# Final residual sum and layernorm tail: new split of chunk pairs over TensorE, GpSimd and VectorE, with variance, power, shift and normalisation per pair instead of per batch

A Trainium2 kernel in raw Bass, reviewed for correctness before it was run.

## The reference

~~~python
import numpy as np
import jax
import jax.numpy as jnp
def _softmax(x, axis=-1):
    return jax.nn.softmax(x, axis=axis)
def _gelu(x):
    return jax.nn.gelu(x, approximate=True)
def _silu(x):
    return jax.nn.silu(x)
def _sigmoid(x):
    return jax.nn.sigmoid(x)
def _layernorm(x, axis=-1, eps=1e-05):
    m = jnp.mean(x, axis=axis, keepdims=True)
    v = jnp.var(x, axis=axis, keepdims=True)
    return (x - m) / jnp.sqrt(v + eps)
def _scatter_add(tgt, idx, src, axis=0):
    return tgt.at[idx].add(src)
def _segment_sum(src, seg, n):
    return jax.ops.segment_sum(src, seg, n)
kernel_name = 'mk_seq_postln_d1_jaxref_r8_343fdb'
def setup_inputs(seed: int=0):
    np.random.seed(seed)
    _w = jnp.asarray
    def _L0_attn_setup():
        import jax, jax.numpy as jnp
        import numpy as np
        NUM_HEADS = 16
        HIDDEN = 128
        HEAD_DIM = HIDDEN // NUM_HEADS
        B, L = (2, 256)
        key = jax.random.key(seed)
        ks = jax.random.split(key, 5)
        scale = 1.0 / np.sqrt(HIDDEN)
        return {'x': jax.random.normal(ks[0], (B, L, HIDDEN), dtype=jnp.float32), 'Wq': jax.random.normal(ks[1], (HIDDEN, HIDDEN), dtype=jnp.float32) * scale, 'Wk': jax.random.normal(ks[2], (HIDDEN, HIDDEN), dtype=jnp.float32) * scale, 'Wv': jax.random.normal(ks[3], (HIDDEN, HIDDEN), dtype=jnp.float32) * scale, 'Wo': jax.random.normal(ks[4], (HIDDEN, HIDDEN), dtype=jnp.float32) * scale}
    _L0_attn_in = _L0_attn_setup()
    def _L0_ffn_setup():
        import jax, jax.numpy as jnp
        import numpy as np
        B, L, D = (2, 128, 128)
        HID, E, K = (256, 8, 2)
        key = jax.random.key(seed)
        ks = jax.random.split(key, 4)
        std = 0.02
        return {'x': jax.random.normal(ks[0], (B, L, D), dtype=jnp.float32), 'router_scale': jnp.ones((D,), dtype=jnp.float32), 'router_w': jax.random.normal(ks[1], (D, E), dtype=jnp.float32) * std, 'gating_w': jax.random.normal(ks[2], (E, 2, HID, D), dtype=jnp.float32) * std, 'linear_w': jax.random.normal(ks[3], (E, HID, D), dtype=jnp.float32) * std, 'per_expert_scale': jnp.ones((E,), dtype=jnp.float32)}
    _L0_ffn_in = _L0_ffn_setup()
    _d = {'L0_attn_x': _L0_attn_in['x'], 'L0_attn_Wq': _L0_attn_in['Wq'], 'L0_attn_Wk': _L0_attn_in['Wk'], 'L0_attn_Wv': _L0_attn_in['Wv'], 'L0_attn_Wo': _L0_attn_in['Wo'], 'L0_ffn_router_scale': _L0_ffn_in['router_scale'], 'L0_ffn_router_w': _L0_ffn_in['router_w'], 'L0_ffn_gating_w': _L0_ffn_in['gating_w'], 'L0_ffn_linear_w': _L0_ffn_in['linear_w'], 'L0_ffn_per_expert_scale': _L0_ffn_in['per_expert_scale']}
    _x0 = _d['L0_attn_x']
    _d['L0_attn_x'] = jax.random.normal(jax.random.fold_in(jax.random.key(seed), 1), (1, 2048, 128), dtype=_x0.dtype)
    del _x0
    return _d
def reference(L0_attn_x, L0_attn_Wq, L0_attn_Wk, L0_attn_Wv, L0_attn_Wo, L0_ffn_router_scale, L0_ffn_router_w, L0_ffn_gating_w, L0_ffn_linear_w, L0_ffn_per_expert_scale):
    def _L0_attn_ref(x, Wq, Wk, Wv, Wo):
        import jax, jax.numpy as jnp
        import numpy as np
        NUM_HEADS = 16
        HIDDEN = 128
        HEAD_DIM = HIDDEN // NUM_HEADS
        B, L = (2, 256)
        b, l, _ = x.shape
        q = (x @ Wq.T).reshape(b, l, NUM_HEADS, HEAD_DIM)
        k = (x @ Wk.T).reshape(b, l, NUM_HEADS, HEAD_DIM)
        v = (x @ Wv.T).reshape(b, l, NUM_HEADS, HEAD_DIM)
        q = jax.nn.elu(q) + 1.0
        k = jax.nn.elu(k) + 1.0
        kv = jnp.einsum('blhd,blhe->blhde', k, v)
        kv_cumsum = jnp.cumsum(kv, axis=1)
        k_cumsum = jnp.cumsum(k, axis=1)
        out = jnp.einsum('blhd,blhde->blhe', q, kv_cumsum)
        normalizer = jnp.clip(jnp.einsum('blhd,blhd->blh', q, k_cumsum), 1e-06, None)
        out = out / normalizer[..., None]
        out = out.reshape(b, l, HIDDEN)
        return out @ Wo.T
    def _L0_ffn_ref(x, router_scale, router_w, gating_w, linear_w, per_expert_scale):
        import jax, jax.numpy as jnp
        import numpy as np
        B, L, D = (2, 128, 128)
        HID, E, K = (256, 8, 2)
        d = x.shape[-1]
        var = jnp.mean(jnp.square(x), axis=-1, keepdims=True)
        r_in = x * jax.lax.rsqrt(var + 1e-06)
        r_in = r_in * jax.lax.rsqrt(jnp.array(d, dtype=r_in.dtype)) * router_scale
        logits = jnp.dot(r_in, router_w).astype(jnp.float32)
        probs = jax.nn.softmax(logits, axis=-1)
        _, top_k_idx = jax.lax.top_k(logits, K)
        indicator = jax.nn.one_hot(top_k_idx, probs.shape[-1], dtype=probs.dtype)
        gate_weights = indicator.sum(axis=-2) * probs
        renorm = jnp.sum(gate_weights, axis=-1, keepdims=True)
        renorm = jnp.where(renorm > 0.0, renorm, 1.0)
        weights = probs / renorm
        top_k_w = jnp.take_along_axis(weights, top_k_idx, axis=-1)
        combine = jnp.einsum('blke,blk->ble', indicator, top_k_w)
        combine = combine * per_expert_scale
        gate0 = jnp.einsum('bld,ehd->bleh', x, gating_w[:, 0])
        gate1 = jnp.einsum('bld,ehd->bleh', x, gating_w[:, 1])
        act = jax.nn.gelu(gate0) * gate1
        out = jnp.einsum('bleh,ehd,ble->bld', act, linear_w, combine)
        return out.astype(x.dtype)
    x = L0_attn_x
    x = _layernorm(x + _L0_attn_ref(x, L0_attn_Wq, L0_attn_Wk, L0_attn_Wv, L0_attn_Wo), axis=-1)
    x = _layernorm(x + _L0_ffn_ref(x, L0_ffn_router_scale, L0_ffn_router_w, L0_ffn_gating_w, L0_ffn_linear_w, L0_ffn_per_expert_scale), axis=-1)
    return x
_drawn_inputs = setup_inputs
def setup_inputs(seed=0):
    import zlib
    import numpy as np
    out = dict(_drawn_inputs(seed))
    spreads = {'L0_ffn_router_scale': (1.0, 0.6), 'L0_ffn_per_expert_scale': (1.0, 0.6)}
    factors = {'L0_attn_Wq': 3.459,
     'L0_ffn_router_w': 8.0,
     'L0_ffn_gating_w': 8.0,
     'L0_ffn_linear_w': 8.0}
    for name, (base, spread) in spreads.items():
        noise = np.random.default_rng([zlib.crc32(name.encode()), seed]).standard_normal(out[name].shape)
        drawn = base * np.exp(spread * noise) if base else spread * noise
        out[name] = jnp.asarray(drawn.astype(out[name].dtype))
    for name, factor in factors.items():
        out[name] = (out[name] * factor).astype(out[name].dtype)
    return out
~~~

## The kernel before

This version passed the check below.

Parts that the change does not touch are left out, as marked.

~~~python
from contextlib import ExitStack
import concourse.bass as bass
from concourse import mybir
from concourse.alu_op_type import AluOpType as ALU
F32 = mybir.dt.float32
F32R = mybir.dt.float32r
I32 = mybir.dt.int32
U32 = mybir.dt.uint32
ACT = mybir.ActivationFunctionType
AX = mybir.AxisListType
P = 128
D = 128
T = 2048
CHUNKS = T // P
GROUP = 4
GROUPS = CHUNKS // GROUP
PAIR = 2
PAIRS = CHUNKS // PAIR
PE_PAIRS = (2, 4, 6)
POOL_PAIRS = (1, 3, 5, 7)
V_CHUNK = CHUNKS - 2
BATCHES = ((0, 1), (1, 3), (3, 5), (5, 7), (7, 8))
H, HD = 16, 8
HE = HD + 1
KV = H * HE * HD
HEADS = [(0, 6), (6, 12), (12, 16)]
E, K, HID = 8, 2, 256
HB = HID // P
REGION = T + P
SPARE = E * REGION
BUFS = 8
FULL = T * K // P
TILES = FULL + E - 1
ROUNDS, REST = divmod(TILES, BUFS)
NSPARE = TILES - FULL
PADS = E + NSPARE
ROW = D + 2
LN_EPS, RMS_EPS, DEN_MIN = 1e-5, 1e-6, 1e-6
BELOW = -3.0e38
CONST = {}
_at = 0
for _name, _n in (("tri", P), ("stri", P), ("ident", P), ("ones", P), ("block", H * HE), ("desc", GROUP * E),
                  ("tok", K * GROUP), ("ebase", E), ("tile", TILES), ("half", GROUP), ("pad", PADS)):
    CONST[_name] = (_at, _at + _n)
    _at += _n
NCONST = _at
class Steps:
    def __init__(self, eng, sem):
        self.eng, self.sem, self.base, self.n = eng, sem, 0, 0
    def start(self, base):
        self.base, self.n = base, 0
    def ready(self, last=0):
        self.eng.wait_ge(self.sem, self.base + self.n - last)
    def did(self, ins):
        ins.then_inc(self.sem, 1)
        self.n += 1
    def chain(self, ins):
        self.did(ins)
        self.ready()
def build(nc, xT, x, wqkv, wo, rw, rscale, pes, gate_w, lin_w, consts, out):
    zbuf = nc.dram_tensor("zbuf", (SPARE + NSPARE * P, ROW), F32, kind="Internal").ap()
    both = nc.dram_tensor("both", (K * T + PADS * P, D), F32, kind="Internal").ap()
    with ExitStack() as ctx:
        def sb(name, shape, dt=F32):
            return ctx.enter_context(nc.sbuf_tensor(name, shape, dt))
        def bank(name, shape):
            return ctx.enter_context(nc.psum_tensor(name, shape, F32))
        def sem(name):
            return ctx.enter_context(nc.semaphore(name))
        C = sb("C", [P, NCONST])
        def const(name):
            a, b = CONST[name]
            return C[:, a:b]
# ... lines 74 to 119 left out
        R = {n: sb("r_" + n, [P, GROUP, E]) for n in names}
# ... lines 121 to 157 left out
        pl = sb("pl", [P, CHUNKS, K, D])
        s1, s2, res = pl[:, :, 0], pl[:, :, 1], pl[:, :, 0]
        fstat = sb("fstat", [P, CHUNKS, 6])
        fmv = sb("fmv", [P, CHUNKS, 2])
        fvar = sb("fvar", [P, CHUNKS])
        frs = sb("frs", [P, CHUNKS])
        fshift = sb("fshift", [P, CHUNKS])
        B = [bank(f"bank{i}", [P, 512]) for i in range(8)]
        qkv_ps = B[0]
# ... lines 167 to 171 left out
        y_ps, lg_ps = B[7][:, 0:D], B[7][:, 256:256 + GROUP * E]
        sum_ps = {g: B[i][:, 0:PAIR * D] for i, g in enumerate(PE_PAIRS)}
        gate_ps, zinT_ps, actT_ps, yout_ps = B[0:2], B[2:4], B[4:6], B[6:8]
        w_loaded = sem("w_loaded")
# ... lines 176 to 271 left out
        def wait_for_rows(eng, g):
            if not has_own(g):
                eng.wait_ge(scattered, 16 * (K * GROUP * (g - 1 if is_last(g) else g) + 1))
        def total_of(g):
            c = slice(PAIR * g, PAIR * g + PAIR)
            return sum_ps[g].rearrange("p (c d) -> p c d", d=D) if g in PE_PAIRS else s2[:, c, :]
        def exists(g, m):
            return not isinstance(g, int) or 0 <= GROUP * g + m < CHUNKS
        def groups(eng, step, start=lambda g: None):
            for m in range(-2, 2):
                step(0, m, None)
# ... lines 283 to 310 left out
        def _(sp):
# ... lines 312 to 327 left out
            def load(g):
                for j in range(GROUP):
                    n = GROUP * g + j
                    sp.wait_ge(qkv_done, n - GROUP + 1)
                    sp.dma_start(xTs[:, j, :], xT[:, bass.ds(n * P, P)]).then_inc(xT_loaded[j], 16)
                if not isinstance(g, int):
                    save_z(g - 2)
            load(1)
            for i in range(GROUP):
                e = slice(i * E // GROUP, (i + 1) * E // GROUP)
                sp.dma_start(w_g[:, e, :], gate_w.rearrange("p (e h) -> p e h", e=E)[:, e, :])\
                  .then_inc(wg_loaded[i], 16)
# ... lines 340 to 345 left out
            sp.wait_ge(pads_done, 1)
            end = sp.alloc_register("rows_end")
            for e in range(E):
                sp.reg_load(end, cnt_i[0:1, e:e + 1])
                at = sp.snap(end, min_val=0, max_val=SPARE - P)
                sp.dma_start(zbuf[bass.ds(at, P), :], pads[:, e, :]).then_inc(padded, 16)
            sp.dma_start(zbuf[SPARE:, :].rearrange("(b p) r -> p b r", p=P), pads[:, E:, :]).then_inc(padded, 16)
# ... lines 353 to 376 left out
            for b in range(BUFS):
                sp.wait_ge(placed[b], 16 * (ROUNDS + (b < REST)))
            for g in range(PAIRS):
                a = K * g * PAIR * P
                sp.dma_start(pl[:, g * PAIR:(g + 1) * PAIR, :, :].rearrange("p c k d -> p c (k d)"),
                             both[a:a + K * PAIR * P, :].rearrange("(c p k) d -> p c (k d)", p=P, k=K))\
                  .then_inc(pl_loaded[g], 16)
            for g in range(PAIRS):
                sp.wait_ge(res_done, PAIR * (g + 1) - (g == PAIRS - 1))
                if g == PAIRS - 1:
                    sp.wait_ge(res_v_done, 1)
                sp.dma_start(out[g * PAIR * P:(g + 1) * PAIR * P, :].rearrange("(c p) d -> p c d", p=P),
                             res[:, g * PAIR:(g + 1) * PAIR, :]).then_inc(stored, 16)
            sp.wait_ge(stored, 16 * PAIRS)
        @block.gpsimd
        def _(pool):
            pool.dma_start(w_r0[:, :], rw).then_inc(scattered, 16)
            pool.memset(v1[:, :, :], 1.0).then_inc(pool_set_up, 1)
            pool.memset(pads[:, :, :], 0.0).then_inc(pool_set_up, 1)
            pool.wait_ge(c_loaded, 16)
            pool.wait_ge(pool_set_up, 2)
            pool.tensor_copy(pads[:, :, D + 1].bitcast(I32), const("pad"))\
                .then_inc(pads_done, 1)
            def outer(g, m):
                n, s = GROUP * g + m, m % GROUP
                pool.wait_ge(phi_done, n + 1)
                after(pool, pre_done, 3 * (n - GROUP + 1))
                a = v1[:, s, :].rearrange("p (h e) -> p h e", e=HE).unsqueeze(3).to_broadcast([P, H, HE, HD])
                b = qk[:, s, D:2 * D].rearrange("p (h d) -> p h d", d=HD).unsqueeze(2).to_broadcast([P, H, HE, HD])
                pool.tensor_tensor(kv[:, s, :].rearrange("p (h e d) -> p h e d", e=HE, d=HD), a, b,
                                   ALU.mult).then_inc(kv_done, 1)
            def norm_pow(g):
                pool.wait_ge(vare_done, g + 1)
                pool.tensor_tensor(rstd[:, :], vare[:, :], const("half"), ALU.pow).then_inc(rstd_done, 1)
            def rms_pow(g):
                pool.wait_ge(zsqe_done, g + 1)
                pool.tensor_tensor(rrms[:, :], zsqe[:, :], const("half"), ALU.pow).then_inc(rrms_done, 1)
            def scatter(g, part=range(GROUP), of_rank=range(K)):
                pool.wait_ge(route_done, g + 1)
                for j in part:
                    pool.wait_ge(rows_done, GROUP * g + j + 1)
                    for r in of_rank:
                        c = r * GROUP + j
                        pool.indirect_dma_start(
                            zbuf, bass.IndirectOffsetOnAxis(ap=slot_of(g)[:, c:c + 1].bitcast(U32), axis=0),
                            rows_of(g)[:, j, r, :], None)\
                            .then_inc(scattered2 if has_own(g) else scattered, 16)
            def step(g, m, route):
                if route == 0:
                    if g >= 2:
                        scatter(g - 2, (0,))
                    norm_pow(g - 1)
                if route == 2:
                    rms_pow(g - 1)
                if exists(g, m + 2):
                    outer(g, m + 2)
                if route == 0 and g >= 2:
                    scatter(g - 2, (1,))
                if route == 2 and g >= 2:
                    scatter(g - 2, (2, 3))
            for m in range(-2, 2):
                step(0, m, None)
            for g in range(GROUPS):
                for m in range(2, 6):
                    step(g, m, m - 2 if g else None)
            last = GROUPS - 1
            norm_pow(last)
            scatter(last - 1, (0,), (0,))
            rms_pow(last)
            scatter(last - 1, (0,), (1,))
            scatter(last - 1, (1, 2, 3))
            scatter(last)
            def place(k, b):
                pool.wait_ge(yout_done, k + 1)
                pool.sem_inc(scatter_go, 1)
                pool.indirect_dma_start(
                    both, bass.IndirectOffsetOnAxis(ap=zin[:, b, D + 1:D + 2].bitcast(U32), axis=0),
                    yout[:, b, :], None).then_inc(placed[b], 16)
            with pool.Fori(0, ROUNDS) as i:
                for b in range(BUFS):
                    place(BUFS * i + b, b)
            for k in range(BUFS * ROUNDS, TILES):
                place(k, k % BUFS)
            def power(n):
                a, b = (PAIR * g for g in BATCHES[n])
                pool.wait_ge(fvar_done, n + 1)
                pool.tensor_tensor(frs[:, a:b], fvar[:, a:b], const("half")[:, 0:b - a], ALU.pow)\
                    .then_inc(frs_done, 1)
            def add(g):
                c = slice(PAIR * g, PAIR * g + PAIR)
                pool.wait_ge(pl_loaded[g], 16)
                pool.tensor_tensor(s1[:, c, :], pl[:, c, 0, :], pl[:, c, 1, :], ALU.add).then_inc(s1_done, 1)
            add(1)
            add(3)
            power(0)
            add(5)
            power(1)
            add(7)
            power(2)
            power(3)
            power(4)
        @block.tensor
        def _(pe):
            def project(g, m):
                n = GROUP * g + m
                pe.wait_ge(xT_loaded[m % GROUP], 16 * (g + m // GROUP + 1))
                after(pe, act_in, 3 * n)
                pe.matmul(qkv_ps[:, 0:3 * D], xTs[:, m % GROUP, :], w_qkv[:, :], start=True, stop=True)\
                  .then_inc(qkv_done, 1)
            def prefix(g, m):
                n, s = GROUP * g + m, m % GROUP
                pe.wait_ge(phi_done, n + 1)
                after(pe, oT_done, n - 1)
                pe.transpose(qT_ps, qk[:, s, 0:D], const("ident")).then_inc(qTp_done, 1)
                pe.wait_ge(kv_done, n + 1)
                for b, (h0, h1) in enumerate(HEADS):
                    after(pe, pre_used, 3 * (n - 1) + b + 1 if not isinstance(g, int) or n else 0)
                    c0, c1 = h0 * HE * HD, h1 * HE * HD
                    pe.matmul(pre_ps[b][:, 0:c1 - c0], const("tri"), kv[:, s, c0:c1], start=True, stop=True)\
                      .then_inc(pre_done, 1)
            def state(g, m):
                n, s = GROUP * g + m, m % GROUP
                pe.wait_ge(state_used, n + 1)
                pe.matmul(state_ps, qk[:, s, D:2 * D], v1[:, s, :], start=False, stop=False,
                          skip_group_check=True).then_inc(state_done, 1)
                pe.wait_ge(qT_done, n + 1)
                after(pe, inter_used, n)
                pe.matmul(inter_ps, qT[:, m % 2, :], state_m[:, m % 2, :], start=True, stop=True)\
                  .then_inc(inter_done, 1)
            def turn_o(g, m):
                n = GROUP * g + m
                pe.wait_ge(o_done, n + 1)
                pe.wait_ge(qT_done, n + 2 if exists(g, m + 1) else CHUNKS)
                pe.transpose(oT_ps, o[:, m % 2, :], const("ident")).then_inc(oTp_done, 1)
            def put_out(g, m):
                n = GROUP * g + m
                after(pe, y_used, n)
                pe.matmul(y_ps, const("ident"), xs[:, at(n), :].rearrange("p c d -> p (c d)"),
                          start=True, stop=False)
                pe.wait_ge(oT_done, n + 1)
                pe.matmul(y_ps, oT[:, m % 2, :], w_o[:, :], start=False, stop=True).then_inc(y_done, 1)
            def turn_z(g):
                pe.wait_ge(z_done, GROUP * g + GROUP)
                for i in range(GROUP):
                    t = pe.transpose(turn_ps[:, i * P:(i + 1) * P], zs[:, i, :], const("ident"))
                t.then_inc(zTp_done, 1)
            def logits(g):
# ... lines 524 to 527 left out
            def turn_last_z():
                pe.wait_ge(z_done, CHUNKS - GROUP // 2)
                for i in range(GROUP // 2):
                    t = pe.transpose(turn_ps[:, i * P:(i + 1) * P], zs[:, i, :], const("ident"))
                t.then_inc(zTp_done, 1)
                pe.wait_ge(v_z_done, GROUP // 2)
                pe.wait_ge(act_in, 3 * CHUNKS)
                for i in range(GROUP // 2, GROUP):
                    t = pe.transpose(qkv_ps[:, i * P:(i + 1) * P], zs[:, i, :], const("ident"))
                t.then_inc(zTp_done, 1)
            def last_logits():
# ... lines 539 to 543 left out
            def ranks(g):
                pe.wait_ge(ind_done, g + 1)
                flat = R["ind"][:, :, :].rearrange("p c e -> p (c e)")
                n = GROUP * E
                pe.matmul(rank_ps[:, 0:n], const("stri"), flat, start=True, stop=True).then_inc(rank_done, 1)
                pe.matmul(rank_ps[:, n:2 * n], const("ones"), flat, start=True, stop=True).then_inc(rank_done, 1)
            def clear_state():
                pe.wait_ge(c_loaded, 16)
# ... lines 552 to 555 left out
            def step(g, m, route):
                if route == 2:
# ... lines 558 to 571 left out
                    return
                first = isinstance(g, int) and g == 0 and m == 1
                if exists(g, m + 2) and not first:
                    project(g, m + 2)
                if isinstance(g, int) and g == 0 and m == -1:
                    clear_state()
                if exists(g, m - 1):
                    prefix(g, m - 1)
                if first:
                    project(g, m + 2)
                if exists(g, m - 2):
# ... lines 583 to 589 left out
                if exists(g, m - 2):
# ... lines 591 to 594 left out
                    put_out(g, m - 2)
                if route == 3 and not exists(g, m - 1):
                    ranks(g - 1)
            groups(pe, step)
# ... lines 599 to 607 left out
            def turn_in(k, b, rnd):
                pe.wait_ge(zin_loaded[b], 16 * (rnd + 1))
                pe.transpose(zinT_ps[b % 2][:, 0:P], zin[:, b, 0:D], const("ident")).then_inc(zinTp_done, 1)
            def gates(k, b, rnd):
                e = expert_of(b)
# ... lines 613 to 618 left out
                pe.matmul(g, zin_lo[:, b % 2, :], hi, start=False, stop=True).then_inc(gate_done, 1)
                if not isinstance(k, int) or k + 1 < TILES:
                    look_up(k + 1, b + 1)
            def output(k, b, rnd):
# ... lines 623 to 642 left out
            for g in PE_PAIRS:
                c = slice(PAIR * g, PAIR * g + PAIR)
                pe.matmul(sum_ps[g], const("ident"), zall[:, c, :].rearrange("p c d -> p (c d)"),
                          start=True, stop=False)
            for g in PE_PAIRS:
                c = slice(PAIR * g, PAIR * g + PAIR)
                pe.wait_ge(pl_loaded[g], 16)
                pe.matmul(sum_ps[g], const("ident"), pl[:, c, 0, :], start=False, stop=False)
                pe.matmul(sum_ps[g], const("ident"), pl[:, c, 1, :], start=False, stop=True).then_inc(sum_done, 1)
        @block.scalar
        def _(ac):
# ... lines 654 to 674 left out
            def copy_y(g, m, aside):
                n, s = GROUP * g + m, m % GROUP
                ac.wait_ge(y_done, n + 1)
                after(ac, negm_done, g + m // GROUP)
                ac.activation(y[:, GROUP if aside else s, :], y_ps, ACT.Identity, accum_out=ysum[:, s:s + 1]).then_inc(y_used, 1)
            def spread(g, chunks=range(GROUP)):
                ac.wait_ge(negm_done, g + 2 if is_last(g) and GROUP - 1 in chunks else g + 1)
                after(ac, y_moved, g)
                for i in chunks:
                    after(ac, ssq_done, GROUP * g + i)
                    ac.activation(junk[:, 0, :], y[:, i, :], ACT.Square, bias=negm[:, i:i + 1],
                                  accum_out=ssq[:, i:i + 1]).then_inc(ssq_done, 1)
            def normalise(g, chunks=range(GROUP)):
# ... lines 688 to 691 left out
                for i in chunks:
                    ac.activation(zs[:, i, :], y[:, i, :], ACT.Identity, bias=shift[:, i:i + 1],
                                  scale=rstd[:, i:i + 1]).then_inc(z_done, 1)
            def move_y(g):
                ac.wait_ge(z_done, GROUP * g + GROUP)
# ... lines 697 to 707 left out
            def copy_last_zT():
                for half, turned in enumerate((turn_ps, qkv_ps)):
                    chunks = slice(half * GROUP // 2, (half + 1) * GROUP // 2)
                    ac.wait_ge(zTp_done, GROUPS + half)
                    ac.copy(zT[:, chunks, :].rearrange("p c t -> p (c t)"),
                            turned[:, chunks.start * P:chunks.stop * P]).then_inc(zT_done, 1)
# ... lines 714 to 764 left out
                if exists(g, m - 2):
                    copy_y(g, m - 2, route == 0)
                if route == 2:
                    if is_last(g):
                        fill_rows(g - 1)
                    exp_logits(g - 1)
                    if is_last(g):
                        spread(g, (0, 1))
                if route == 3:
                    if is_last(g):
                        spread(g, (3,))
                    else:
                        fill_rows(g - 1)
                if isinstance(g, int) and g == 0 and m >= 2:
                    split_weights(m - 2)
            groups(ac, step)
            last = GROUPS - 1
            ahead = range(GROUP // 2)
            normalise(last, ahead)
            squares(last, ahead)
            copy_last_zT()
            copy_logits(last)
            exp_logits(last)
            ac.preload_act_table_set("gelu_apprx_tanh_and_others")
            fill_rows(last)
            def split_zin(k, b, rnd):
                ac.wait_ge(zinTp_done, k + 1)
                ac.copy(zin_hi[:, b % 2, :], zinT_ps[b % 2][:, 0:P]).then_inc(zin_hi_done, 1)
            def gelu_gate(k, b, rnd):
                ac.wait_ge(gate_done, k + 1)
                ac.activation(gelu[:, b % 2, :], gate_ps[b % 2][:, 0:HID], ACT.Gelu_apprx_tanh).then_inc(gelu_done, 1)
            def copy_actT(k, b, rnd):
                ac.wait_ge(actTp_done, k + 1)
                ac.copy(actT[:, b % 2, :, :].rearrange("p h t -> p (h t)"), actT_ps[b % 2][:, 0:HID])\
                  .then_inc(actT_done, 1)
            tiles(ac, (0, split_zin), (1, gelu_gate), (2, copy_actT))
            for n, (first, end) in enumerate(BATCHES):
                ac.wait_ge(fshift_done, n + 1)
                ac.wait_ge(frs_done, n + 1)
                for g in range(first, end):
                    for j in range(PAIR):
                        i = PAIR * g + j
                        if i != V_CHUNK:
                            ac.activation(res[:, i, :], total_of(g)[:, j, :], ACT.Identity, bias=fshift[:, i:i + 1],
                                          scale=frs[:, i:i + 1]).then_inc(res_done, 1)
        @block.vector
        def _(ve):
            st = Steps(ve, dve_steps)
            ve.memset(zero[:, :], 0.0).then_inc(set_up, 1)
            ve.wait_ge(c_loaded, 16)
            ve.tensor_copy(tok[:, :], const("tok")).then_inc(set_up, 1)
            ve.wait_ge(wr_loaded, 32)
            ve.wait_ge(scattered, 16)
            ve.wait_ge(z_saved, 16)
            ve.tensor_scalar(w_r[:, :], w_r0[:, :], w_rs[:, 0:1], None, ALU.mult).then_inc(set_up, 1)
            st.chain(ve.tensor_copy(base[:, 0, :], const("ebase")))
            lead = st.n
            def heads(t, n=H):
                return t.rearrange("p (h e) -> p h e", e=HE)
            def features(g, m):
                n, s = GROUP * g + m, m % GROUP
                ve.wait_ge(act_in, 3 * (n + 1))
                after(ve, state_done, n - GROUP + 1)
                after(ve, kv_done, n - GROUP + 1)
                ve.scalar_tensor_tensor(out=qk[:, s, :], in0=eqk[:, m % 2, :], scalar=1.0, in1=rqk[:, m % 2, :],
                                        op0=ALU.min, op1=ALU.add).then_inc(phi_done, 1)
            def mask_state(g, m):
                n = GROUP * g + m
                if isinstance(g, int) and n < 1:
                    ve.wait_ge(state_zero, 1)
                else:
                    ve.wait_ge(state_done, n)
                after(ve, inter_done, n - 1)
                ve.tensor_tensor(state_m[:, m % 2, :], state_ps, const("block"), ALU.mult).then_inc(state_used, 1)
            def attend(g, m, between):
                n, s = GROUP * g + m, m % GROUP
                q = qk[:, s, 0:D].rearrange("p (h d) -> p h d", d=HD)
                for b, (h0, h1) in enumerate(HEADS):
                    ve.wait_ge(pre_done, 3 * n + b + 1)
                    if b == 0:
                        after(ve, summed, n)
# ... lines 846 to 867 left out
                ve.wait_ge(inter_used, n + 1)
                ve.tensor_scalar(den[:, :], heads(num2[:, :])[:, :, HD], DEN_MIN, None, ALU.max).then_inc(den_done, 1)
                between(6)
                ve.wait_ge(den_done, n + 1)
# ... lines 872 to 882 left out
            def tt(out, a, b, op, last=0):
                st.ready(last)
                st.did(ve.tensor_tensor(out, a, b, op))
            def ts(out, a, s1, s2, op0, op1=None, last=0):
                st.ready(last)
                st.did(ve.tensor_scalar(out, a, s1, s2, op0) if op1 is None else
                       ve.tensor_scalar(out, a, s1, s2, op0, op1))
            def reduce(out, a, op, last=0):
                st.ready(last)
# ... lines 892 to 895 left out
            def copy(out, a, last=0):
                st.ready(last)
                st.did(ve.tensor_copy(out, a))
            desc = const("desc").rearrange("p (c e) -> p c e", e=E)
            A = {n: t[:, :, :] for n, t in R.items()} | {n: t[:, :] for n, t in R1.items()}
            rank_of, tot_of = rank[:, 0], rank[:, 1]
            def mean(g, a, b):
                ve.wait_ge(y_used, GROUP * g + b)
                ve.tensor_scalar(negm[:, a:b], ysum[:, a:b], -1.0 / D, None, ALU.mult).then_inc(negm_done, 1)
            def mean_and_variance(g, i):
                if i == 1:
                    mean(g, 0, GROUP)
                if i == 4:
                    ve.wait_ge(ssq_done, GROUP * g + GROUP)
                    ve.tensor_scalar(vare[:, :], ssq[:, :], 1.0 / D, LN_EPS, ALU.mult, ALU.add)\
                      .then_inc(vare_done, 1)
                if i == 8:
# ... lines 913 to 915 left out
            def choose(g, i):
                if i == 1:
# ... lines 918 to 920 left out
                    else:
                        ve.wait_ge(zsq_done, GROUP * g + GROUP)
                    ve.tensor_scalar(zsqe[:, :], zsq[:, :], D * RMS_EPS, None, ALU.add).then_inc(zsqe_done, 1)
                if i == 3:
                    ve.wait_ge(lgs_done, g + 1)
# ... lines 926 to 948 left out
            def weigh_and_place(g, i):
# ... lines 950 to 980 left out
                if i == 8:
# ... lines 982 to 987 left out
                    reduce(slot_f[:, :].rearrange("p (r c) -> p r c", c=GROUP), pos12[:, :, :, :], ALU.add, last=1)
                    ts(tok[:, :], tok[:, :], float(K * GROUP * P), None, ALU.add, last=1)
                    copy(base[:, 0, :], base[:, GROUP, :], last=1)
                    st.ready(2)
# ... lines 992 to 1000 left out
            def squares_behind():
                for i in behind:
# ... lines 1003 to 1005 left out
                    ve.scalar_tensor_tensor(out=junk[:, 0, :], in0=zs[:, i, :], scalar=1.0, in1=zs[:, i, :],
                                            op0=ALU.mult, op1=ALU.mult,
                                            accum_out=zsq[:, i:i + 1]).then_inc(v_zsq_done, 1)
            parts = (mean_and_variance, lambda g, i: None, choose, weigh_and_place)
            def step(g, m, route):
                def between(i):
                    if route == 2 and i == 5 and is_last(g):
                        mean(g, 0, GROUP - 1)
                    if route is not None:
                        parts[route](g - 1, i)
                if route == 0 and (not isinstance(g, int) or g > 1):
                    ve.wait_ge(route_done, g - 1)
                if exists(g, m - 1):
# ... lines 1019 to 1033 left out
            ROUTE_STEPS = 12 + 21
# ... lines 1035 to 1046 left out
            st.chain(ve.scalar_tensor_tensor(out=nt_f[:, :], in0=base[:, 0, :], scalar=float(P - 1),
                                             in1=const("ebase"), op0=ALU.add, op1=ALU.subtract))
            st.chain(ve.tensor_copy(nt_i[:, :], nt_f[:, :]))
            st.chain(ve.tensor_scalar(nt_s[:, :], nt_i[:, :], P.bit_length() - 1, None, ALU.arith_shift_right))
            st.chain(ve.tensor_copy(ntile[:, :], nt_s[:, :]))
            cum = ntile
# ... lines 1053 to 1061 left out
            st.ready()
            tt(pskip[:, :, :], past[:, :, :], skip[0:1, :].unsqueeze(1).to_broadcast([1, TILES, E]), ALU.mult)
            st.ready()
            st.chain(ve.tensor_reduce(te_f[:, :], past[:, :, :], AX.X, ALU.add))
            st.chain(ve.tensor_reduce(tr_f[:, :], pskip[:, :, :], AX.X, ALU.add))
            st.chain(ve.tensor_scalar(te_g[:, :], te_f[:, :], float(E - 1), None, ALU.min))
            st.chain(ve.tensor_copy(tile_e[:, :], te_g[:, :]))
            st.chain(ve.scalar_tensor_tensor(out=tr_g[:, :], in0=num_t, scalar=float(P), in1=tr_f[:, :],
                                             op0=ALU.mult, op1=ALU.add))
            ve.tensor_copy(tile_r[:, :], tr_g[:, :]).then_inc(table_done, 1)
            ve.wait_ge(table_done, 1)
            ve.wait_ge(w_hi_done, E)
            for e in range(E):
                ve.tensor_tensor(w_lo[:, e, :], w_g[:, e, :], w_hi[:, e, :].bitcast(F32),
                                 ALU.subtract).then_inc(w_lo_done, 1)
            def rest_zin(k, b, rnd):
                ve.wait_ge(zin_hi_done, k + 1)
                ve.tensor_tensor(zin_lo[:, b % 2, :], zinT_ps[b % 2][:, 0:P], zin_hi[:, b % 2, :].bitcast(F32),
                                 ALU.subtract).then_inc(zin_lo_done, 1)
            def activate(k, b, rnd):
                ve.wait_ge(gelu_done, k + 1)
                ve.scalar_tensor_tensor(out=act[:, b % 2, :], in0=gelu[:, b % 2, :], scalar=zin[:, b, D:D + 1],
                                        in1=gate_ps[b % 2][:, HID:2 * HID], op0=ALU.mult, op1=ALU.mult)\
                  .then_inc(act_done, 1)
            def take(k, b, rnd):
                ve.wait_ge(yp_done, k + 1)
                ve.tensor_copy(yout[:, b, :], yout_ps[b % 2][:, 0:D]).then_inc(yout_done, 1)
            tiles(ve, (0, rest_zin), (3, take), (1, activate))
            ve.wait_ge(z_saved, 16 * (GROUPS + 1))
            def total(g):
                c = slice(PAIR * g, PAIR * g + PAIR)
                if g in POOL_PAIRS:
                    ve.wait_ge(s1_done, POOL_PAIRS.index(g) + 1)
                else:
                    ve.wait_ge(pl_loaded[g], 16)
                    ve.tensor_tensor(s1[:, c, :], pl[:, c, 0, :], pl[:, c, 1, :], ALU.add).then_inc(s1v_done, 1)
                    ve.wait_ge(s1v_done, 1)
                ve.tensor_tensor(s2[:, c, :], s1[:, c, :], zall[:, c, :], ALU.add).then_inc(s2_done, 1)
            def statistics(g):
                if g in PE_PAIRS:
                    ve.wait_ge(sum_done, PE_PAIRS.index(g) + 1)
                else:
                    ve.wait_ge(s2_done, sum(h not in PE_PAIRS for h in range(g + 1)))
                for j in range(PAIR):
                    ve.bn_stats(fstat[:, PAIR * g + j, :], total_of(g)[:, j, :]).then_inc(fstat_done, 1)
            def aggregate(g):
                ve.wait_ge(fstat_done, PAIR * (g + 1))
                for i in range(PAIR * g, PAIR * g + PAIR):
                    ve.bn_aggr(fmv[:, i, :], fstat[:, i, :]).then_inc(fmv_done, 1)
            def variances(n):
                a, b = (PAIR * g for g in BATCHES[n])
                ve.wait_ge(fmv_done, b)
                ve.tensor_scalar(fvar[:, a:b], fmv[:, a:b, 1], LN_EPS, None, ALU.add).then_inc(fvar_done, 1)
            def shifts(n):
                a, b = (PAIR * g for g in BATCHES[n])
                ve.wait_ge(frs_done, n + 1)
                ve.scalar_tensor_tensor(out=fshift[:, a:b], in0=fmv[:, a:b, 0], scalar=-1.0, in1=frs[:, a:b],
                                        op0=ALU.mult, op1=ALU.mult).then_inc(fshift_done, 1)
            ends = [end for _, end in BATCHES]
            for g in range(PAIRS + 1):
                if g < PAIRS and g not in PE_PAIRS:
                    total(g)
                if g:
                    aggregate(g - 1)
                if g < PAIRS:
                    statistics(g)
                if g in ends:
                    variances(ends.index(g))
                if g - 1 in ends:
                    shifts(ends.index(g - 1))
            for n in range(len(ends)):
                if ends[n] + 1 > PAIRS:
                    shifts(n)
            ve.wait_ge(fshift_done, len(BATCHES))
            ve.tensor_scalar(res[:, V_CHUNK, :], s2[:, V_CHUNK, :], frs[:, V_CHUNK:V_CHUNK + 1],
                             fshift[:, V_CHUNK:V_CHUNK + 1], ALU.mult, ALU.add).then_inc(res_v_done, 1)
def constants():
    import numpy as np
    c = np.zeros((P, NCONST), np.float32)
    i = np.arange(P)
    def put(name, v):
        a, b = CONST[name]
        c[:, a:b] = v
    put("tri", i[:, None] <= i[None, :])
    put("stri", i[:, None] < i[None, :])
    put("ident", np.eye(P))
    put("ones", 1.0)
    put("block", (i[:, None] // HD) == (np.arange(H * HE)[None, :] // HE))
    put("desc", np.tile(E - np.arange(E), GROUP)[None, :])
    put("tok", K * i[:, None] + (np.arange(K)[:, None] + K * P * np.arange(GROUP)[None, :]).reshape(1, -1))
    put("ebase", (np.arange(E) * REGION)[None, :])
    put("tile", np.arange(TILES)[None, :])
    put("half", -0.5)
    put("pad", K * T + i[:, None] + P * np.arange(PADS)[None, :])
    return c
def kernel(**inputs):
    import numpy as np
    import concourse.bacc as bacc
    from concourse.bass_utils import run_bass_kernel_spmd
    a = {k: np.asarray(v) for k, v in inputs.items()}
    x = a["L0_attn_x"].reshape(T, D)
    wqkv = np.concatenate([a["L0_attn_Wq"].T, a["L0_attn_Wk"].T, a["L0_attn_Wv"].T], axis=1)
    arrays = {
        "xT": x.T,
        "x": x,
        "wqkv": wqkv,
        "wo": a["L0_attn_Wo"].T,
        "rw": a["L0_ffn_router_w"],
        "rscale": a["L0_ffn_router_scale"].reshape(D, 1),
        "pes": np.broadcast_to(a["L0_ffn_per_expert_scale"].reshape(1, E), (P, E)),
        "gate_w": a["L0_ffn_gating_w"].transpose(3, 0, 1, 2).reshape(D, E * 2 * HID),
# ... lines 1173 to 1177 left out
    args = [nc.dram_tensor("in_" + k, v.shape, F32, kind="ExternalInput").ap() for k, v in arrays.items()]
    out = nc.dram_tensor("out_0", (T, D), F32, kind="ExternalOutput").ap()
# ... lines 1180 to 1183 left out
~~~

## The change

The last stage adds the two expert outputs to the residual and applies the closing layernorm. The change gives pairs 3, 5 and 7 to TensorE, which sums them in PSUM, pairs 1, 2, 4 and 6 to GpSimd, and pair 0 to VectorE. The `BATCHES` table goes away: variance, power, shift and normalisation now run pair by pair in a software pipeline two pairs deep. The last pair is still split, with VectorE normalising chunk 14 and ScalarE chunk 15, so that the tail is short.

~~~diff
--- before.py
+++ after.py
@@ -15,12 +15,11 @@
 GROUP = 4
 GROUPS = CHUNKS // GROUP
 PAIR = 2
 PAIRS = CHUNKS // PAIR
-PE_PAIRS = (2, 4, 6)
-POOL_PAIRS = (1, 3, 5, 7)
+PE_PAIRS = (3, 5, 7)
+POOL_PAIRS = (1, 2, 4, 6)
 V_CHUNK = CHUNKS - 2
-BATCHES = ((0, 1), (1, 3), (3, 5), (5, 7), (7, 8))
 H, HD = 16, 8
 HE = HD + 1
 KV = H * HE * HD
 HEADS = [(0, 6), (6, 12), (12, 16)]
@@ -456,26 +455,21 @@
                 for b in range(BUFS):
                     place(BUFS * i + b, b)
             for k in range(BUFS * ROUNDS, TILES):
                 place(k, k % BUFS)
-            def power(n):
-                a, b = (PAIR * g for g in BATCHES[n])
-                pool.wait_ge(fvar_done, n + 1)
-                pool.tensor_tensor(frs[:, a:b], fvar[:, a:b], const("half")[:, 0:b - a], ALU.pow)\
-                    .then_inc(frs_done, 1)
+            def power(g):
+                c = slice(PAIR * g, PAIR * g + PAIR)
+                pool.wait_ge(fvar_done, g + 1)
+                pool.tensor_tensor(frs[:, c], fvar[:, c], const("half")[:, 0:PAIR], ALU.pow).then_inc(frs_done, 1)
             def add(g):
                 c = slice(PAIR * g, PAIR * g + PAIR)
                 pool.wait_ge(pl_loaded[g], 16)
                 pool.tensor_tensor(s1[:, c, :], pl[:, c, 0, :], pl[:, c, 1, :], ALU.add).then_inc(s1_done, 1)
-            add(1)
-            add(3)
-            power(0)
-            add(5)
-            power(1)
-            add(7)
-            power(2)
-            power(3)
-            power(4)
+            for g in range(PAIRS + 2):
+                if g in POOL_PAIRS:
+                    add(g)
+                if g >= 2:
+                    power(g - 2)
         @block.tensor
         def _(pe):
             def project(g, m):
                 n = GROUP * g + m
@@ -797,17 +791,16 @@
                 ac.wait_ge(actTp_done, k + 1)
                 ac.copy(actT[:, b % 2, :, :].rearrange("p h t -> p (h t)"), actT_ps[b % 2][:, 0:HID])\
                   .then_inc(actT_done, 1)
             tiles(ac, (0, split_zin), (1, gelu_gate), (2, copy_actT))
-            for n, (first, end) in enumerate(BATCHES):
-                ac.wait_ge(fshift_done, n + 1)
-                ac.wait_ge(frs_done, n + 1)
-                for g in range(first, end):
-                    for j in range(PAIR):
-                        i = PAIR * g + j
-                        if i != V_CHUNK:
-                            ac.activation(res[:, i, :], total_of(g)[:, j, :], ACT.Identity, bias=fshift[:, i:i + 1],
-                                          scale=frs[:, i:i + 1]).then_inc(res_done, 1)
+            for g in range(PAIRS):
+                ac.wait_ge(fshift_done, g + 1)
+                ac.wait_ge(frs_done, g + 1)
+                for j in range(PAIR):
+                    i = PAIR * g + j
+                    if i != V_CHUNK:
+                        ac.activation(res[:, i, :], total_of(g)[:, j, :], ACT.Identity, bias=fshift[:, i:i + 1],
+                                      scale=frs[:, i:i + 1]).then_inc(res_done, 1)
         @block.vector
         def _(ve):
             st = Steps(ve, dve_steps)
             ve.memset(zero[:, :], 0.0).then_inc(set_up, 1)
@@ -1094,9 +1087,9 @@
                     ve.wait_ge(s1_done, POOL_PAIRS.index(g) + 1)
                 else:
                     ve.wait_ge(pl_loaded[g], 16)
                     ve.tensor_tensor(s1[:, c, :], pl[:, c, 0, :], pl[:, c, 1, :], ALU.add).then_inc(s1v_done, 1)
-                    ve.wait_ge(s1v_done, 1)
+                    ve.wait_ge(s1v_done, sum(h not in PE_PAIRS + POOL_PAIRS for h in range(g + 1)))
                 ve.tensor_tensor(s2[:, c, :], s1[:, c, :], zall[:, c, :], ALU.add).then_inc(s2_done, 1)
             def statistics(g):
                 if g in PE_PAIRS:
                     ve.wait_ge(sum_done, PE_PAIRS.index(g) + 1)
@@ -1107,34 +1100,30 @@
             def aggregate(g):
                 ve.wait_ge(fstat_done, PAIR * (g + 1))
                 for i in range(PAIR * g, PAIR * g + PAIR):
                     ve.bn_aggr(fmv[:, i, :], fstat[:, i, :]).then_inc(fmv_done, 1)
-            def variances(n):
-                a, b = (PAIR * g for g in BATCHES[n])
-                ve.wait_ge(fmv_done, b)
-                ve.tensor_scalar(fvar[:, a:b], fmv[:, a:b, 1], LN_EPS, None, ALU.add).then_inc(fvar_done, 1)
-            def shifts(n):
-                a, b = (PAIR * g for g in BATCHES[n])
-                ve.wait_ge(frs_done, n + 1)
-                ve.scalar_tensor_tensor(out=fshift[:, a:b], in0=fmv[:, a:b, 0], scalar=-1.0, in1=frs[:, a:b],
+            def variances(g):
+                c = slice(PAIR * g, PAIR * g + PAIR)
+                ve.wait_ge(fmv_done, PAIR * (g + 1))
+                ve.tensor_scalar(fvar[:, c], fmv[:, c, 1], LN_EPS, None, ALU.add).then_inc(fvar_done, 1)
+            def shifts(g):
+                c = slice(PAIR * g, PAIR * g + PAIR)
+                ve.wait_ge(frs_done, g + 1)
+                ve.scalar_tensor_tensor(out=fshift[:, c], in0=fmv[:, c, 0], scalar=-1.0, in1=frs[:, c],
                                         op0=ALU.mult, op1=ALU.mult).then_inc(fshift_done, 1)
-            ends = [end for _, end in BATCHES]
-            for g in range(PAIRS + 1):
+            for g in range(PAIRS + 2):
                 if g < PAIRS and g not in PE_PAIRS:
                     total(g)
-                if g:
+                if 1 <= g <= PAIRS:
                     aggregate(g - 1)
                 if g < PAIRS:
                     statistics(g)
-                if g in ends:
-                    variances(ends.index(g))
-                if g - 1 in ends:
-                    shifts(ends.index(g - 1))
-            for n in range(len(ends)):
-                if ends[n] + 1 > PAIRS:
-                    shifts(n)
-            ve.wait_ge(fshift_done, len(BATCHES))
-            ve.tensor_scalar(res[:, V_CHUNK, :], s2[:, V_CHUNK, :], frs[:, V_CHUNK:V_CHUNK + 1],
+                if 1 <= g <= PAIRS:
+                    variances(g - 1)
+                if g >= 2:
+                    shifts(g - 2)
+            ve.wait_ge(fshift_done, PAIRS)
+            ve.tensor_scalar(res[:, V_CHUNK, :], total_of(PAIRS - 1)[:, 0, :], frs[:, V_CHUNK:V_CHUNK + 1],
                              fshift[:, V_CHUNK:V_CHUNK + 1], ALU.mult, ALU.add).then_inc(res_v_done, 1)
 def constants():
     import numpy as np
     c = np.zeros((P, NCONST), np.float32)
~~~

## The check

The check is the build for the chip, then a run in the instruction-level simulator with its race detector on. The run must end, and the outputs must be finite and agree with the reference within bounds. The ways it can end:

A. it passes
B. a data race: two accesses to the same memory (SBUF, PSUM or DRAM) that nothing orders, a PSUM bank conflict among them
C. a semaphore race: a wait that different increments can meet, or an increment or clear that is not ordered with a wait and can change what the wait sees
D. deadlock or hang: instructions wait on each other for ever, whether the build finds the cycle, the simulator stops, or the run times out
E. NaN or inf turns up in an output or on the way
F. wrong values: finite, but they differ from the reference by more than the check allows
G. a read of memory that was never written or still holds another tile's data, or an access out of bounds
H. the build refuses the kernel: no space, an operand or instruction that the hardware rules do not allow, or a check of the builder such as low-precision accumulation
I. the chip stops the program with an error

## The review, before the run

**Order and deadlock.** GpSimd now runs add1, add2, power0, power1, add4, power2, power3, add6, power4 to power7. VectorE at trip g runs total(g), aggregate(g-1), statistics(g), variances(g-1), shifts(g-2).
- total(4) needs `s1_done` 3. add4 sits behind power1, which needs `fvar_done` 2 from trip 2.
- total(6) needs add6, behind power3, which needs `fvar_done` 4 from trip 4.
- shifts(g-2) at trip g needs power(g-2), whose variance was issued at trip g-1. There is no cycle.

**Counts.**
- `s1_done` rises in the order 1, 2, 4, 6, matching `POOL_PAIRS.index(g) + 1`.
- `sum_done` rises in the order 3, 5, 7, matching `PE_PAIRS.index(g) + 1`.
- `s2_done` rises for pairs 0, 1, 2, 4, 6. The waits are 1, 2, 3, 4, 5.
- `s1v_done` is incremented once, and pair 0 waits for 1.
- `fstat_done` and `fmv_done` give two per pair, against `PAIR * (g + 1)`.
- `fvar_done`, `frs_done` and `fshift_done` each reach 8, and every wait is g+1 or `PAIRS`.
- `res_done` reaches 15, matching `PAIR * (g + 1) - (g == PAIRS - 1)`. Chunk 14 is covered by `res_v_done`.

Each of these counts has one incrementing engine, so no wait can be met by the wrong increment.

**SBUF aliasing.** `s1` and `res` are `pl[:, :, 0]`, and `s2` is `pl[:, :, 1]`. For TensorE pairs, `res` overwrites what the matmuls read. The chain `sum_done`, `bn_stats`, `fmv_done`, `fvar_done`, `frs_done`, `fshift_done` puts both writers after that read. The column slices of `fvar`, `frs` and `fshift` are disjoint per pair. `const("half")[:, 0:PAIR]` fits in its four columns.

**PSUM.** `sum_ps` still uses banks 0, 1 and 2, now for pairs 3, 5 and 7. Each accumulation group has its own bank, so `start=True` clears nobody else's bits. ScalarE on pair 3 reads bank 0, and `bn_stats` on pair 5 reads bank 1. `bn_stats` on any bank finishes before the `fshift_done` value that lets ScalarE read it.

The last pair is different. Previously pair 7 was a GpSimd pair, so `s2[:, V_CHUNK, :]` and ScalarE's `total_of(7)` were both in SBUF. Now `total_of(7)` is `sum_ps[7]`, which is `B[2][:, 0:256]`.
- VectorE: `ve.wait_ge(fshift_done, PAIRS)`, then `total_of(PAIRS - 1)[:, 0, :]`, which is bank 2, columns 0–127.
- ScalarE: `ac.wait_ge(fshift_done, g + 1)` with g = 7, then `total_of(g)[:, j, :]` with j = 1, which is bank 2, columns 128–255.

Both reads cover all 128 partitions and hang on the same value, `fshift_done` = 8. `frs_done` = 8 is already implied by shifts(7). Neither engine waits for the other: `res_done` and `res_v_done` are awaited only by SP. The two reads are therefore unordered in one bank and all four quadrants.

The Trainium skill's page "PSUM — Partial Sum Buffer" says the guard must be per bank and quadrant, not per address, and that a ScalarE read against a VectorE read collides even at disjoint columns. ScalarE may still be on chunks 12 and 13 when VectorE starts, so the accesses need not overlap in one timing. Nothing enforces that, and a detector working from ordering would report it.

Elsewhere the kernel orders shared banks carefully. `gelu_done` comes before VectorE reads the other half of `gate_ps`, and `zin_hi_done` before `rest_zin` reads `zinT_ps`.

**Rest.** The VectorE operand is one PSUM tensor with SBUF pointer scalars, which is legal. Index 0 of pair 7 is chunk 14, so the values are right. The omitted TensorE waits on `zall` could matter now that chunks 14 and 15 are read there. The old pair 6 already read the same final group of four.

**Least trust:** the final `ve.tensor_scalar` against ScalarE's chunk 15 in bank 2. The remaining doubt is whether the detector counts two reads as a bank conflict.

A 0.30, B 0.62, C 0.01, D 0.02, E 0.01, F 0.01, G 0.01, H 0.01, I 0.01

Forecast: B

## The result

The version failed with a data race.

~~~text
PsumBankConflict: PSUM bank conflict (core 0): Activation READ(bank2) and the earlier DVE READ(bank2) both use PSUM bank 2, partitions 0-31, and nothing orders them: the earlier instruction is DVE instruction #533 and engine Activation is only synchronized with DVE instructions through #532. Two engines may not access one 2048-byte PSUM bank within the same 32-partition quadrant at the same time, reads included and whether or not their bytes overlap (here partitions 0-127 on DVE and 0-127 on Activation): the bank is one single-ported RAM per partition and the hardware does not arbitrate. On trn2 the NEFF runs to completion and NRT reports TRAINIUM_NC_ERROR_TYPE_PSUM_COLLISION (NRT_EXEC_COMPLETED_WITH_ERR, code 1004), a colliding read can return corrupted data and a colliding Activation or DVE write is mostly dropped; measured for every pairing of a PE write, an Activation read or write and a DVE read or write in one block, clean across quadrants and across banks. Order the two with a semaphore wait, or put them on different banks. (neuron-cc's scheduler fences such pairs, in a pass concourse does not run; Tile serializes the accesses to each PSUM bank.)
Prior Instruction I-3443 : DVE TensorScalarPtr wait:S[fshift_done]>=8 out=[dt.float32@pl_set+3584:[[4096, 128], [1, 128]]] in=[dt.float32@bank2_set:[[512, 128], [1, 128]], dt.float32@frs_set+14:[[16, 128], [1, 1]], dt.float32@fshift_set+14:[[16, 128], [1, 1]]] op0=AluOpType.mult reverse0=False op1=AluOpType.add reverse1=False apply_transpose=False is_tensor_scalar_addr=False is_scalar_tensor_tensor=False is_tensor_tensor_scan=False negate_second_output=False  update:S[res_v_done]++1
Current Instruction I-2421 : ACT Activation wait:S[frs_done]>=8 out=[dt.float32@pl_set+3840:[[4096, 128], [1, 128]]] in=[dt.float32@bank2_set+128:[[512, 128], [1, 128]], dt.float32@fshift_set+15:[[16, 128], [1, 1]], dt.float32@frs_set+15:[[16, 128], [1, 1]], 0] func=ActivationFunctionType.Identity  update:S[res_done]++1
~~~

## The repair

A later version passed the same check. Against the failing version:

~~~diff
--- before.py
+++ after.py
@@ -12,19 +12,19 @@
 D = 128
 T = 2048
 CHUNKS = T // P
 GROUP = 4
 GROUPS = CHUNKS // GROUP
 PAIR = 2
 PAIRS = CHUNKS // PAIR
 PE_PAIRS = (3, 5, 7)
 POOL_PAIRS = (1, 2, 4, 6)
-V_CHUNK = CHUNKS - 2
+V_PAIR = PAIRS - 1
 H, HD = 16, 8
 HE = HD + 1
 KV = H * HE * HD
 HEADS = [(0, 6), (6, 12), (12, 16)]
 E, K, HID = 8, 2, 256
 HB = HID // P
 REGION = T + P
 SPARE = E * REGION
 BUFS = 8
@@ -375,21 +375,22 @@
                 sp.dma_start(zin[:, b, :], zbuf[bass.ds(at_row, P), :]).then_inc(zin_loaded[b], 16)
             for b in range(BUFS):
                 sp.wait_ge(placed[b], 16 * (ROUNDS + (b < REST)))
             for g in range(PAIRS):
                 a = K * g * PAIR * P
                 sp.dma_start(pl[:, g * PAIR:(g + 1) * PAIR, :, :].rearrange("p c k d -> p c (k d)"),
                              both[a:a + K * PAIR * P, :].rearrange("(c p k) d -> p c (k d)", p=P, k=K))\
                   .then_inc(pl_loaded[g], 16)
             for g in range(PAIRS):
-                sp.wait_ge(res_done, PAIR * (g + 1) - (g == PAIRS - 1))
-                if g == PAIRS - 1:
-                    sp.wait_ge(res_v_done, 1)
+                if g == V_PAIR:
+                    sp.wait_ge(res_v_done, PAIR)
+                else:
+                    sp.wait_ge(res_done, PAIR * (g + 1))
                 sp.dma_start(out[g * PAIR * P:(g + 1) * PAIR * P, :].rearrange("(c p) d -> p c d", p=P),
                              res[:, g * PAIR:(g + 1) * PAIR, :]).then_inc(stored, 16)
             sp.wait_ge(stored, 16 * PAIRS)
         @block.gpsimd
         def _(pool):
             pool.dma_start(w_r0[:, :], rw).then_inc(scattered, 16)
             pool.memset(v1[:, :, :], 1.0).then_inc(pool_set_up, 1)
             pool.memset(pads[:, :, :], 0.0).then_inc(pool_set_up, 1)
             pool.wait_ge(c_loaded, 16)
@@ -786,26 +787,25 @@
                 ac.copy(zin_hi[:, b % 2, :], zinT_ps[b % 2][:, 0:P]).then_inc(zin_hi_done, 1)
             def gelu_gate(k, b, rnd):
                 ac.wait_ge(gate_done, k + 1)
                 ac.activation(gelu[:, b % 2, :], gate_ps[b % 2][:, 0:HID], ACT.Gelu_apprx_tanh).then_inc(gelu_done, 1)
             def copy_actT(k, b, rnd):
                 ac.wait_ge(actTp_done, k + 1)
                 ac.copy(actT[:, b % 2, :, :].rearrange("p h t -> p (h t)"), actT_ps[b % 2][:, 0:HID])\
                   .then_inc(actT_done, 1)
             tiles(ac, (0, split_zin), (1, gelu_gate), (2, copy_actT))
-            for g in range(PAIRS):
+            for g in range(V_PAIR):
                 ac.wait_ge(fshift_done, g + 1)
                 ac.wait_ge(frs_done, g + 1)
                 for j in range(PAIR):
                     i = PAIR * g + j
-                    if i != V_CHUNK:
-                        ac.activation(res[:, i, :], total_of(g)[:, j, :], ACT.Identity, bias=fshift[:, i:i + 1],
-                                      scale=frs[:, i:i + 1]).then_inc(res_done, 1)
+                    ac.activation(res[:, i, :], total_of(g)[:, j, :], ACT.Identity, bias=fshift[:, i:i + 1],
+                                  scale=frs[:, i:i + 1]).then_inc(res_done, 1)
         @block.vector
         def _(ve):
             st = Steps(ve, dve_steps)
             ve.memset(zero[:, :], 0.0).then_inc(set_up, 1)
             ve.wait_ge(c_loaded, 16)
             ve.tensor_copy(tok[:, :], const("tok")).then_inc(set_up, 1)
             ve.wait_ge(wr_loaded, 32)
             ve.wait_ge(scattered, 16)
             ve.wait_ge(z_saved, 16)
@@ -1116,20 +1116,22 @@
                 if 1 <= g <= PAIRS:
                     aggregate(g - 1)
                 if g < PAIRS:
                     statistics(g)
                 if 1 <= g <= PAIRS:
                     variances(g - 1)
                 if g >= 2:
                     shifts(g - 2)
             ve.wait_ge(fshift_done, PAIRS)
-            ve.tensor_scalar(res[:, V_CHUNK, :], total_of(PAIRS - 1)[:, 0, :], frs[:, V_CHUNK:V_CHUNK + 1],
-                             fshift[:, V_CHUNK:V_CHUNK + 1], ALU.mult, ALU.add).then_inc(res_v_done, 1)
+            for j in range(PAIR):
+                i = PAIR * V_PAIR + j
+                ve.tensor_scalar(res[:, i, :], total_of(V_PAIR)[:, j, :], frs[:, i:i + 1], fshift[:, i:i + 1],
+                                 ALU.mult, ALU.add).then_inc(res_v_done, 1)
 def constants():
     import numpy as np
     c = np.zeros((P, NCONST), np.float32)
     i = np.arange(P)
     def put(name, v):
         a, b = CONST[name]
         c[:, a:b] = v
     put("tri", i[:, None] <= i[None, :])
     put("stri", i[:, None] < i[None, :])
~~~

## Which parts matter

Each of these was run through the same check:

- only the part of the repair at lines 800 to 802 (from `if i != V_CHUNK:`) of the failing version: failed with a data race, as before
- the repair without its part at lines 384 to 386 (from `sp.wait_ge(res_done, PAIR * (g + 1) - (g == PAIRS - 1))`) of the failing version: deadlocked ("DeadlockException: Deadlock detected! / simulate(): machine quiescent with 5 timeline(s) still parked — deadlock: /   core 0 I-3448: parked on SemWait { wait: SyncWait { sync_type: semaphore, id: 97, ant_name: Some("barrier_Pool_Activation_PE_DVE_SP_release"), wait_mode: sem_ge_imm, wait_value: Some(1), wait_reg: None }, receive_overhead_ns: 4 }")
- the repair without its part at lines 795 to 795 (from `for g in range(PAIRS):`) of the failing version: failed with a data race, as before

## Why

**The fault.** The change moves pair 7 to TensorE with `PE_PAIRS = (3, 5, 7)`. `sum_ps` then takes index 2, so `total_of(7)` is `B[2][:, 0:256]` in PSUM. In the version before the change, pair 7 was a GpSimd pair and `total_of(7)` was `s2` in SBUF.

The split of the last pair between two engines was kept.
- VectorE reads `total_of(PAIRS - 1)[:, 0, :]`, chunk 14, bank 2 columns 0–127.
- ScalarE reads `total_of(g)[:, j, :]` with g = 7 and j = 1, chunk 15, columns 128–255. The guard `if i != V_CHUNK:` leaves it only that chunk.

The message shows the same operands: `bank2_set` on DVE and `bank2_set+128` on Activation, each over 128 partitions.

**The order of events.** Trip g = 9 of the VectorE loop runs only `shifts(7)`, which raises `fshift_done` to 8. The next VectorE instruction is the `tensor_scalar`. ScalarE waits for `fshift_done` 8 and `frs_done` 8, so it knows VectorE only as far as `shifts(7)`. This fits "only synchronized with DVE instructions through #532" with the `tensor_scalar` as #533. `res_v_done` is awaited only by SP, and VectorE does not wait for ScalarE's `res_done` here. Nothing orders the two reads of one bank in the same quadrants, so the detector reports them.

**The repair.** ScalarE's loop becomes `for g in range(V_PAIR):`, so it stops after pair 6 and never reads bank 2 at this stage. VectorE normalises both chunks of pair 7 in `for j in range(PAIR):`. Bank 2 then has one reader, and its TensorE writes are ordered before it through `sum_done`. Pairs 3 and 5 keep ScalarE as reader of banks 0 and 1, after `bn_stats`, through `fshift_done`. This removes the conflict itself and does not merely silence the check.

**What the part runs decide.**
- The repair without line 795 still races. ScalarE then runs pair 7 as well, while VectorE also handles both of its chunks.
- Dropping the `if i != V_CHUNK:` guard alone still races. It gives ScalarE both chunks and leaves VectorE on chunk 14. The guard is not the cause; its removal only follows from `V_CHUNK` going away.
- The repair without lines 384–386 deadlocks. ScalarE makes 7 × 2 = 14 increments of `res_done`. In SP's code the wait at g = 7 for `PAIR * (g + 1) - (g == PAIRS - 1)` = 15 stands before the last store. ScalarE's loop has ended by then, so no fifteenth increment exists and SP waits for ever. The printed line shows one instruction parked on a barrier release. That SP's wait is the root comes from the count, as the line does not name `res_done`. These lines do not remove the race; they match SP to the new counts, with `res_v_done` at `PAIR`.

The `V_PAIR` definition and the new VectorE loop belong with line 795: they name the pair and produce chunk 15. Neither was removed on its own.

**Not involved.** The removal of `BATCHES`, the new order of `power` and `add`, the per-pair `variances` and `shifts`, and the new `s1v_done` wait are all kept in the version that passed.

**Not settled.** Another way would be to keep the split and let VectorE wait for `res_done` 15 before its `tensor_scalar`: not run. The message does not say whether the two reads overlapped in time in this simulation.

## On a chip

It can do harm on a chip when the two reads overlap: the Trainium skill's page "PSUM — Partial Sum Buffer" reports that a ScalarE read against a VectorE read in one bank and quadrant raises `PSUM_COLLISION` (status 1004), even at disjoint columns, and that colliding reads mostly return wrong data. The code does not force them apart; whether they would meet in a given run is not shown.

## The review in hindsight

The review named the fault, the two instructions and the bank, and chose the right letter. The deciding step was to follow `total_of(7)` through the new `PE_PAIRS` into `sum_ps[7]` and write out both column ranges. It then saw that both engines hang on `fshift_done` = 8 while "`res_done` and `res_v_done` are awaited only by SP".

It kept 0.30 for a pass because of "whether the detector counts two reads as a bank conflict". The review had the rule itself right, that read against read collides. Its doubt was about the detector, which the page does not describe; the check's list does name a PSUM bank conflict under B, so less doubt was warranted.

One closing argument was thin: "The old pair 6 already read the same final group of four." Being in one group does show that chunks 14 and 15 of `zall` are ready, but only because one `sp.dma_start` in `save_z` writes the whole group, which the review did not say. The version that passed keeps that read, so no harm came of it.

## What to carry to other kernels

When a change moves a buffer from SBUF to PSUM, list again every engine that reads it: two readers that were free to run together in SBUF need an order if they share a bank and a quadrant, even on disjoint columns. A semaphore value that releases two engines does not by itself order them with each other. When work then moves from one engine to another, recount every wait on both completion semaphores; here the old wait for 15 against 14 increments was a deadlock.
